# A change to a kernel

A Trainium2 kernel in raw Bass. Each change is traced through the code before it is run; then its result is given, and at the end why.

## The inputs

The reference program's inputs, by name, type and shape:

~~~text
x: float32 [6250, 128]
src: int32 [100000]
dst: int32 [100000]
edge_attr_16: float32 [100000, 16]
L0_gnn_Wq: float32 [128, 128]
L0_gnn_Wk: float32 [128, 128]
L0_gnn_Wv: float32 [128, 128]
L0_gnn_W0: float32 [128, 128]
L0_gnn_ln1_g: float32 [128]
L0_gnn_ln1_b: float32 [128]
L0_gnn_fc1_w: float32 [128, 512]
L0_gnn_fc1_b: float32 [512]
L0_gnn_fc2_w: float32 [512, 128]
L0_gnn_fc2_b: float32 [128]
L0_gnn_ln2_g: float32 [128]
L0_gnn_ln2_b: float32 [128]
L1_gnn_req_emb: float32 [1, 16]
L1_gnn_W1f: float32 [160, 128]
L1_gnn_b1f: float32 [128]
L1_gnn_W2f: float32 [128, 128]
L1_gnn_b2f: float32 [128]
L1_gnn_W1b: float32 [160, 128]
L1_gnn_b1b: float32 [128]
L1_gnn_W2b: float32 [128, 128]
L1_gnn_b2b: float32 [128]
L1_gnn_Wu: float32 [128, 128]
L1_gnn_bu: float32 [128]
L1_gnn_eps: float32 [1]
~~~

## The kernel

This version passes the check below. Parts that the changes do not touch are left out, as marked.

~~~python
from contextlib import ExitStack
import concourse.bass as bass
from concourse import mybir
F32 = mybir.dt.float32
BF16 = mybir.dt.bfloat16
I32 = mybir.dt.int32
ALU = mybir.AluOpType
ACT = mybir.ActivationFunctionType
AX_X = mybir.AxisListType.X
ds = bass.ds
P = 128
N = 6250
D = 128
E = 100000
H = 8
# ... lines 16 to 18 left out
EA = 16
HALF = E // 2
# ... lines 21 to 23 left out
TILES = N // NT
# ... lines 25 to 28 left out
VT = 2 * TILES
AW = DH + 1
RW = H * AW
G0 = 17
CH0 = G0 * P
QUADS = ((0, 4), (4, 4), (8, 3), (11, 3), (14, 3))
NQ = len(QUADS)
PVA = 9
HW = H * G0
# ... lines 38 to 59 stand in the diff
def gnn_kernel(nc, x, src, dst, ea, wq, wk, wv, w0, ln1g, ln1b, fc1w, fc1b, fc2w, fc2b, ln2g, ln2b,
               req, w1f, b1f, w2f, b2f, w1b, b1b, w2b, b2b, wu, bu, eps, out):
    with ExitStack() as ctx:
        def dram(name, shape, dt):
            return nc.dram_tensor(name, shape, dt, kind="Internal").ap()
        def sb(name, shape, dt=F32):
            return ctx.enter_context(nc.sbuf_tensor(name, shape, dt))
        def sem(name):
            return ctx.enter_context(nc.semaphore(name))
# ... lines 69 to 73 left out
        d1 = dram("d1", (ALL1,), F32)
        i1 = dram("i1", (ALL1,), I32)
        ea1 = dram("ea1", (ALL1, EA), F32)
        first1 = dram("first1", (NB,), F32)
        tabs = [dram(f"tab{l}", ((TE0, TE1)[l], 5), I32) for l in range(2)]
        negs = [dram(f"neg{l}", ((TE0, TE1)[l],), F32) for l in range(2)]
        keeps = dram("keeps", (TE0,), F32)
        ways = dram("ways", (TE1, 2), F32)
        xs = sb("xs", [P, TILES * D])
# ... lines 83 to 89 stand in the diff
        fc1_sb = sb("fc1_sb", [P, FF])
        fc2_sb = sb("fc2_sb", [P, FC, D])
        fc1b_sb = sb("fc1b_sb", [P, FC])
        rows = sb("rows", [P, 5, D])
        w1x = sb("w1x", [P, 2 * D])
        w1blk = sb("w1blk", [KE + 1, 2 * EN])
# ... lines 96 to 101 left out
        bucol = sb("bucol", [P, 1])
        dbu = sb("dbu", [2, D])
        epsc = sb("epsc", [P, 1])
        eps_ln = sb("eps_ln", [P, 1])
        tab_sb = [sb(f"tab_sb{l}", [1, 5 * (TE0, TE1)[l]], I32) for l in range(2)]
# ... lines 107 to 114 stand in the diff
        ARENA = 37400
        arena = sb("arena", [P, ARENA])
        top = [0]
        def carve(n, start=None):
            if start is not None:
                top[0] = start
            a = arena[:, top[0]:top[0] + n]
            top[0] += n
            assert top[0] <= ARENA, top[0]
            return a
# ... lines 125 to 172 left out
        cum = carve(VT)
        spos = carve(VT)
        hotv = carve(VT)
        col = carve(8)
# ... lines 177 to 187 left out
        nTx = carve(GRP * P)
        res2 = carve(GRP * D)
        yst = carve(GRP * 2 * D)
# ... lines 191 to 212 stand in the diff
        s_pre = sem("s_pre"); s_dst_out = sem("s_dst_out"); s_prev = sem("s_prev"); s_pen = sem("s_pen")
        s_cnt = sem("s_cnt"); s_ac = sem("s_ac"); s_seg = sem("s_seg"); s_tab = sem("s_tab"); s_tabo = sem("s_tabo")
        s_tabi = sem("s_tabi"); s_arr = sem("s_arr"); s_ea = sem("s_ea"); s_eac = sem("s_eac"); s_dv = sem("s_dv")
        s_wq = sem("s_wq"); s_init = sem("s_init"); s_bank = sem("s_bank"); s_xcp = sem("s_xcp"); s_wu = sem("s_wu");
        l_ld = [sem(f"l_ld{k}") for k in range(2)]
        l_ix = [sem(f"l_ix{k}") for k in range(2)]
        l_g = [[sem(f"l_g{u}_{k}") for k in range(NQ)] for u in range(2)]
        l_hot = sem("l_hot"); l_hT = sem("l_hT"); l_st = sem("l_st"); l_q = sem("l_q"); l_prod = sem("l_prod")
        l_pq = sem("l_pq"); l_pqc = sem("l_pqc"); l_penl = sem("l_penl"); l_dcr = sem("l_dcr")
        l_ml = sem("l_ml"); l_lr = sem("l_lr"); l_xy = sem("l_xy"); l_cd = sem("l_cd"); l_d = sem("l_d"); l_e = sem("l_e")
        l_pva = sem("l_pva"); l_pvb = sem("l_pvb"); l_agg = sem("l_agg"); l_rsc = sem("l_rsc"); l_acc = sem("l_acc")
        l_over = sem("l_over")
        n_a = sem("n_a"); n_aTp = sem("n_aTp"); n_aT = sem("n_aT"); n_emb = sem("n_emb")
        n_v = [sem(f"n_v{k}") for k in range(3)]
        n_s = [sem(f"n_s{k}") for k in range(3)]
        n_h1 = sem("n_h1"); n_hTp = sem("n_hTp")
        n_hT = sem("n_hT"); n_f1 = sem("n_f1"); n_f1s = sem("n_f1s"); n_f2 = sem("n_f2")
        n_h1c = sem("n_h1c"); n_x1 = sem("n_x1"); n_x1c = sem("n_x1c"); n_xTp = sem("n_xTp"); n_xT = sem("n_xT")
# ... lines 231 to 236 stand in the diff
        m_hid = sem("m_hid"); m_con = sem("m_con"); m_agg = sem("m_agg"); m_acc = sem("m_acc")
        f_o = sem("f_o"); f_r = sem("f_r"); f_x = sem("f_x"); f_tp = sem("f_tp"); f_var = sem("f_var"); f_sd = sem("f_sd")
        f_out = sem("f_out"); f_dma = sem("f_dma"); s_first = sem("s_first")
# ... lines 240 to 242 left out
        v3 = lambda a, b: a.rearrange("p (b c) -> p b c", b=b)
        def bases(eng, *pairs):
            for s_, lag in pairs:
                eng.sem_inc(s_, BASE - lag)
        def counter(eng, name, start):
            c = eng.alloc_register(name)
            eng.reg_mov(c, start)
            return c
# ... lines 251 to 255 left out
        def passes3(eng, one_pass, between=None):
            one_pass(0, None, None)
            one_pass(1, 0, None)
            if between:
                between()
            with eng.Fori(0, GROUPS - 2) as i:
# ... lines 262 to 267 stand in the diff
            def link(ins, apart=False):
                ins.then_inc(s_, 1)
                eng.reg_add(made, made, 1)
                if apart:
                    eng.wait_ge(s_, 1)
                eng.wait_ge(s_, made)
            return link
        @block.sync
        def _(sp):
# ... lines 277 to 320 left out
            def store_table(l):
                sp.wait_ge(s_tab, l + 1)
                rows_ = (TE0, TE1)[l]
# ... lines 324 to 340 left out
            def load_chunk(chunk, u):
                off = sp.value_load(tab_sb[0][0:1, ds(5 * chunk, 1)], min_val=0, max_val=E)
                sp.dma_start(v3(idx, 2)[:, u, :], i0[ds(off, CH0)].rearrange("(p g) -> p g", g=G0)).then_inc(l_ix[u], 16)
                sp.dma_start(v3(dcol, 2)[:, u, :], d0[ds(off + 1, CH0)].rearrange("(p g) -> p g", g=G0)).then_inc(l_ld[u], 16)
                for k in range(2):
                    sp.dma_start(v3(pen, 4)[:, 2 * u + k, :],
                                 pen0[ds(off + k * G0, CH0)].rearrange("(p g) -> p g", g=G0)).then_inc(l_ld[u], 16)
            def next_chunk(chunk, u):
                sp.wait_ge(s_arr, 16 * 6)
                sp.wait_ge(l_d, used)
                load_chunk(chunk, u)
                sp.reg_add(used, used, 1)
# ... lines 353 to 359 stand in the diff
            with sp.Fori(0, n0) as i:
                for u in range(2):
                    next_chunk(i * 2 + (u + 3), 1 - u)
# ... lines 363 to 365 left out
            sp.dma_start(way_sb[:, :], ways.rearrange("(a e) f -> a (e f)", a=1).to_broadcast([P, 2 * TE1])).then_inc(s_tabi, 16)
# ... lines 367 to 372 left out
                sp.wait_ge(n_yo, 32 * i + 32)
                sp.sem_inc(n_yfree, 1)
            sp.wait_ge(s_eac, 32)
# ... lines 376 to 412 stand in the diff
        def _(pool):
            g = nc.gpsimd
            g.memset(ident[:, :], 0.0).then_inc(s_const, 1)
            g.memset(ones[:, :], 1.0).then_inc(s_const, 1)
            pool.wait_ge(s_const, 2)
# ... lines 418 to 424 stand in the diff
            g.affine_select(out=fill, in_=fill, compare_op=ALU.not_equal, fill=-BIG, base=-1,
                            pattern=[[0, FW]], channel_multiplier=1).then_inc(s_pool, 1)
            pool.wait_ge(s_pool, 2)
            g.memset(fill[0:1, :], -1.0).then_inc(s_pool, 1)
            g.iota(iota_e, [[2, 64]], base=0, channel_multiplier=0, allow_small_or_imprecise_dtypes=True).then_inc(s_pool, 1)
            g.iota(thr, [[1, TILES]], base=0, channel_multiplier=0, allow_small_or_imprecise_dtypes=True).then_inc(s_pool, 1)
            pool.wait_ge(s_x, 16)
# ... lines 432 to 455 left out
            landed = counter(pool, "landed", 16)
# ... lines 457 to 492 left out
            pool.wait_ge(n_yo, 32 * GROUPS)
            pool.wait_ge(m_buf, 4)
            pool.reg_mov(slot_free, BASE - 1)
# ... lines 496 to 502 stand in the diff
                pool.wait_ge(m_agg, slot_free)
                for k, (s0, n) in enumerate(PIECES):
                    for t in range(s0, s0 + n):
                        g.indirect_dma_start(yg_s[:, u, t, :], None, y_tab,
                                             bass.IndirectOffsetOnAxis(ap=v3(idx1, 2)[:, u, t:t + 1], axis=0)).then_inc(m_g[u][k], 16)
# ... lines 508 to 513 stand in the diff
                gather_edges(1)
# ... lines 515 to 520 stand in the diff
            a = nc.scalar
            row = lambda t: t.rearrange("(a n) -> a n", a=1)
            act.dma_start(w0_sb[:, :], w0).then_inc(s_w2, 16)
            act.dma_start(fc1_sb[:, :], fc1w).then_inc(s_w2, 16)
            act.dma_start(fc2_sb[:, :, :], fc2w.rearrange("(c p) d -> p c d", p=P)).then_inc(s_w2, 16)
            act.dma_start(fc1b_sb[:, :], fc1b.rearrange("(c p) -> p c", p=P), allow_slow_non_contiguous=True).then_inc(s_w2, 16)
            for k, t in enumerate((ln1g, ln1b, fc2b, ln2g, ln2b)):
                act.dma_start(rows[:, k, :], row(t).to_broadcast([P, D])).then_inc(s_w2, 16)
            for k, (w, b) in enumerate(((w1f, b1f), (w1b, b1b))):
                act.dma_start(w1x[:, k * D:(k + 1) * D], w[0:D, :]).then_inc(s_w2, 16)
                act.dma_start(w1r[:, k * D:(k + 1) * D], w[D + EA:D + 2 * EA, :]).then_inc(s_w2, 16)
                act.dma_start(b1row[:, k * D:(k + 1) * D], row(b)).then_inc(s_w2, 16)
            for k, w in enumerate((w2f, w2b, wu)):
                act.dma_start(w2wu[:, k * D:(k + 1) * D], w).then_inc(s_w2, 16)
            act.dma_start(bucol[:, :], bu.rearrange("(p a) -> p a", a=1)).then_inc(s_w2, 16)
# ... lines 536 to 542 stand in the diff
            act.dma_start(b2col[:, 0:1], b2f.rearrange("(p a) -> p a", a=1)).then_inc(s_w2, 16)
            act.dma_start(b2col[:, 1:2], b2b.rearrange("(p a) -> p a", a=1)).then_inc(s_w2, 16)
            act.sem_inc(s_kvst, 1)
            tiles1 = v3(dsti.bitcast(BF16)[:, 0:2 * EQ], 2)[0:EP, 1, :]
            def act_first(new, old):
# ... lines 548 to 552 left out
                if old is not None:
# ... lines 554 to 556 left out
                    for t in range(GRP):
                        last = a.activation(cmpb[0:EP, (2 * t + 1) * EQ:(2 * t + 2) * EQ], tiles1, ACT.Sign,
                                            bias=thr[0:EP, ds(old * GRP + t, 1)], scale=-1.0,
                                            accum_out=cnt[0:EP, ds(old * GRP + (TILES + t), 1)])
                    last.then_inc(s_ac, 1)
                    act.wait_ge(s_ac, old + 1)
            passes(act, act_first)
# ... lines 564 to 572 stand in the diff
            act.wait_ge(s_init, 3)
            n0 = act.value_load(iters_sb[0:1, 0:1], min_val=1, max_val=ITERS0)
            bases(act, (l_st, 0), (l_pqc, 0), (l_e, 0), (l_rsc, 0), (l_penl, 0), (l_dcr, 1))
            last_ = counter(act, "act_last", BASE)
            now = counter(act, "act_now", BASE + 1)
            quad_ = counter(act, "act_quad", BASE + 1)
            landed_ = counter(act, "act_landed", 48)
            rows_ = contrib[:, H:].rearrange("p (g h w) -> p g h w", g=G0, h=H)
# ... lines 581 to 586 left out
            def act_hot(u, k):
# ... lines 588 to 591 left out
                if k >= NQ - 2:
                    at = (2 * u + k - (NQ - 2)) * P
# ... lines 594 to 598 left out
            def act_edges(u, new, old):
# ... lines 600 to 604 left out
                if old is not None:
                    into = act.value_load(tab_sb[0][0:1, ds(5 * old + 2, 1)], min_val=0, max_val=TILES * RW)
# ... lines 607 to 635 left out
            def relu(new, c):
                act.wait_ge(n_f1, new * FC + (c + 1))
                a.activation(v3(ffT, FC)[:, c, :], bank(4 + 2 * (c % 2), 2)[:, 0:GRP * P], ACT.Relu,
                             bias=fc1b_sb[:, c:c + 1]).then_inc(n_f1s, 1)
            def act_pass(new, mid, old):
# ... lines 641 to 658 left out
                if old is not None:
# ... lines 660 to 664 left out
                    a.activation(yst, bank(4, 3)[:, 0:GRP * 2 * D], ACT.Copy).then_inc(n_ys, 1)
# ... lines 666 to 668 left out
            a.activation(mark[:, 3:4], eps_ln[:, :], ACT.Copy).then_inc(m_buf, 1)
            act.wait_ge(m_buf, 4)
# ... lines 671 to 681 stand in the diff
                a.activation(dcr1, v3(dcol1, 2)[:, u, :], ACT.Identity, bias=nj[1][:, ds(chunk, 1)]).then_inc(m_dcr, 1)
# ... lines 683 to 720 stand in the diff
            tp = nc.tensor.transpose
            pe.wait_ge(s_const, 5)
# ... lines 723 to 742 left out
            passes(pe, pe_first)
            pe.wait_ge(s_cnt, 1)
# ... lines 745 to 751 stand in the diff
                last = tp(bank(0)[:, k * D:(k + 1) * D], w2wu[:, k * D:(k + 1) * D], ident[:, :])
            last.then_inc(s_wmm, 1)
# ... lines 754 to 757 left out
            pe.wait_ge(s_wcp, 1)
# ... lines 759 to 767 left out
            last_ = counter(pe, "pe_last", BASE)
            now = counter(pe, "pe_now", BASE + 1)
# ... lines 770 to 772 left out
            def hot_T(u, k):
                s0, n = QUADS[k]
                to = bank(2 + (u + k) % 2)
# ... lines 776 to 780 left out
                if k >= NQ - 2:
                    at = 2 * u + k - (NQ - 2)
# ... lines 783 to 889 left out
            pe.sem_inc(n_xTp, 1)
            passes3(pe, pe_pass)
# ... lines 892 to 972 stand in the diff
            tt, ts = v.tensor_tensor, v.tensor_scalar
            link = linker(dve, s_dv)
            v.memset(xs[96:P, :], 0.0).then_inc(s_zero, 1)
            v.memset(ps[:, :], 0.0).then_inc(s_bank, 1)
            v.memset(w1blk[:, :], 0.0).then_inc(s_blk, 1)
            v.memset(reql[:, :], 0.0).then_inc(s_blk, 1)
            v.memset(b2col[:, :], 0.0).then_inc(s_blk, 1)
# ... lines 980 to 1022 left out
            def chunk_table(l):
                nv, size, rows_ = ((TILES, CH0, TE0), (NB, -W, TE1))[l]
# ... lines 1025 to 1037 left out
                link(ts(nch[:, 0:nv], nch[:, 0:nv], -MAGIC, float(l), ALU.add, ALU.add))
                link(v.tensor_tensor_scan(cum[:, 0:nv], ones[:, 0:nv], nch[:, 0:nv], 0.0, op0=ALU.mult, op1=ALU.add))
                step = float(W if l else CH0)
# ... lines 1041 to 1047 stand in the diff
                c = lambda n: col[0:rows_, n:n + 1]
                which, below, off, tile, way = (c(n) for n in range(5))
                link(ts(hotv[0:rows_, 0:nv], cum[0:rows_, 0:nv], k, 0.0, ALU.is_le, ALU.add, accum_out=which))
# ... lines 1051 to 1061 left out
                link(ts(below, which, float(nv), float(2 * E), ALU.is_ge, ALU.mult))
                link(tt(off, off, below, ALU.add))
                link(ts(off, off, float(end), None, ALU.min))
# ... lines 1065 to 1071 stand in the diff
                    ts(entry[:, 3:4], way, float(EN), None, ALU.mult)
                    ts(tbe[0:rows_, 5:6], off, -1.0, None, ALU.mult)
                    ts(tbe[0:rows_, 7:8], way, -1.0, 1.0, ALU.mult, ALU.add)
                    link(v.tensor_copy(tbe[0:rows_, 8:9], way))
                else:
# ... lines 1077 to 1080 left out
                    ts(entry[:, 3:4], which, 0.0, None, ALU.mult)
                    ts(entry[:, 4:5], which, 0.0, None, ALU.mult)
                    link(ts(tbe[0:rows_, 5:6], tile, -float(NT), None, ALU.mult))
# ... lines 1084 to 1090 stand in the diff
            dve.wait_ge(s_init, 3)
            dve.wait_ge(s_wcp, 4)
            n0 = dve.value_load(iters_sb[0:1, 0:1], min_val=1, max_val=ITERS0)
            bases(dve, (l_hot, 0), (l_pq, 0), (l_prod, -2), (l_ml, 0), (l_xy, 0), (l_d, 0), (l_pva, 0), (l_pvb, 0), (l_acc, 0))
            last_ = counter(dve, "dve_last", BASE)
            now = counter(dve, "dve_now", BASE + 1)
            quad_ = counter(dve, "dve_quad", BASE + 3)
            landed_ = counter(dve, "dve_landed", 48)
# ... lines 1099 to 1102 left out
            rows_ = contrib[:, H:].rearrange("p (g h w) -> p g h w", g=G0, h=H)
# ... lines 1104 to 1113 left out
            def scores(u, k):
                s0, n = QUADS[k]
# ... lines 1116 to 1121 left out
                done = v.tensor_reduce(sco_s[:, u, :].rearrange("p (h g) -> p g h", h=H)[:, s0:s0 + n, :],
# ... lines 1123 to 1126 left out
            def dve_edges(u, new, old):
# ... lines 1128 to 1164 left out
                if old is not None:
                    dve.wait_ge(l_rsc, last_)
                    at = atmp.rearrange("p (h w) -> p h w", h=H)
# ... lines 1168 to 1204 left out
            def dve_pass(new, mid, old):
                xg = lambda at: v3(xs[:, ds(at * (GRP * D), GRP * D)], GRP)
                if new is not None:
                    sums = acc0[:, ds(new * (GRP * RW), GRP * RW)].rearrange("p (t h w) -> p t h w", t=GRP, h=H)
# ... lines 1209 to 1244 left out
            dve.wait_ge(n_x1c, GROUPS + 1)
            dve.wait_ge(m_pool, 2)
            v.memset(mark[:, 0:1], 0.0).then_inc(m_buf, 2)
# ... lines 1248 to 1335 stand in the diff
        'L1_gnn_W2b', 'L1_gnn_b2b', 'L1_gnn_Wu', 'L1_gnn_bu', 'L1_gnn_eps']
_OUTS = [((6250, 128), 'float32')]
def kernel(**inputs):
# ... lines 1339 to 1355 left out
~~~

## The check

Each version is built for the chip and then run in the instruction-level simulator with its race detector on. The run must end, and the outputs must be finite and agree with the reference within bounds. A version can fail by a data race, a semaphore race, a deadlock, NaN or inf, wrong values, a read of memory that it has not written, or a refusal by the build. The simulator fills memory that was never written with NaN and refuses most reads of bytes that still belong to an earlier tile.

## Change 1, to the kernel above

~~~diff
--- before.py
+++ after.py
@@ -38,22 +38,25 @@
 TE0 = 104
 ITERS0 = (-(-E // CH0) + TILES - 1) // 2
 assert 2 * ITERS0 + 3 <= TE0 <= P
-W = 160
-W2 = W // 2
+W = P
+G1 = 14
+CH1 = G1 * P
 NW = N + W
-BLK = -(-HALF // CH0)
+BLK = -(-HALF // CH1)
 NB = 2 * BLK
-BASE1 = BLK * CH0
+BASE1 = BLK * CH1
 END1 = BASE1 + HALF
-ALL1 = (NB + 1) * CH0
-TE1 = 104
-ITERS1 = (NB + N // W) // 2
-assert 2 * ITERS1 + 3 <= TE1 <= P
-EG = 6
+ALL1 = (NB + 1) * CH1
+TE1 = 112
+ITERS1 = (NB + N // W - 2) // 2
+assert 2 * ITERS1 + 7 <= TE1 <= P
+EG = 7
 KE = EG * EA
+KR = KE - EA
 EN = EG * D
-PIECES = ((0, 6), (6, 6), (12, 5))
+PIECES = ((0, 4), (4, 3), (7, 4), (11, 3))
 NP_ = len(PIECES)
+NE = G1 // EG
 MAGIC = 1.5 * 2 ** 23
 BASE = 8
 EP, EQ = 125, 400
@@ -83,7 +86,6 @@
         ident = sb("ident", [P, P])
         iota_row = sb("iota_row", [P, P])
         iota_col = sb("iota_col", [P, 1])
-        iota_w = sb("iota_w", [P, W])
         ones = sb("ones", [P, P])
         wqkv = sb("wqkv", [P, 3 * D])
         w0_sb = sb("w0_sb", [P, D])
@@ -107,8 +109,8 @@
         iters_sb = sb("iters_sb", [1, 4], I32)
         nj = [sb(f"nj{l}", [P, (TE0, TE1)[l]]) for l in range(2)]
         way_sb = sb("way_sb", [P, 2 * TE1])
-        eat = sb("eat", [P, 2 * EG * NP_ * EA])
-        eaT = sb("eaT", [KE + 1, 2 * NP_ * P])
+        eat = sb("eat", [P, 2 * G1 * EA])
+        eaT = sb("eaT", [KE + 1, 2 * NE * P])
         keep = sb("keep", [P, TE0])
         mark = sb("mark", [P, 4])
         reql_one = sb("reql_one", [1, KE + 1])
@@ -191,22 +193,23 @@
         acc1 = carve(2 * NW)
         deg = carve(NW)
         assert top[0] <= small
-        yg = carve(2 * G0 * D, 0)
-        hot1 = carve(2 * G0 * W)
+        yg = carve(2 * G1 * D, 0)
+        hot1 = carve(2 * G1 * W)
         hsum = carve(2 * W)
+        hred = carve(7 * W)
         sel = carve(4)
-        idx1 = carve(2 * G0).bitcast(I32)
-        dcol1 = carve(2 * G0)
-        dcr1 = carve(G0)
+        idx1 = carve(2 * G1).bitcast(I32)
+        dcol1 = carve(2 * G1)
+        dcr1 = carve(G1)
         outT = carve(W)
-        fout = carve(2 * 2 * D)
-        norm3 = [carve(n) for n in (2 * 6, 2 * 2, 2, 2)]
+        fout = carve(2 * D)
+        norm3 = [carve(n) for n in (6, 2, 1, 1)]
         assert top[0] <= (TILES + 1) * RW + 8000
         ps = ctx.enter_context(nc.psum_tensor("ps", [P, 8 * 512], F32))
         def bank(b, n=1):
             return ps[:, b * 512:(b + n) * 512]
         s_zero = sem("s_zero"); s_const = sem("s_const"); s_pool = sem("s_pool")
-        s_w = sem("s_w"); s_w2 = sem("s_w2"); s_blk = sem("s_blk"); s_x = sem("s_x"); s_dst = sem("s_dst")
+        s_w = sem("s_w"); s_w2 = sem("s_w2"); s_w3 = sem("s_w3"); s_blk = sem("s_blk"); s_x = sem("s_x"); s_dst = sem("s_dst")
         s_wmm = sem("s_wmm"); s_wcp = sem("s_wcp")
         s_xTp = sem("s_xTp"); s_xT = sem("s_xT"); s_q = sem("s_q"); s_kv = sem("s_kv")
         s_qs = sem("s_qs"); s_kvst = sem("s_kvst"); s_kvo = sem("s_kvo"); s_kvfree = sem("s_kvfree");
@@ -231,6 +234,7 @@
         n_y = sem("n_y"); n_ys = sem("n_ys"); n_yo = sem("n_yo"); n_yfree = sem("n_yfree")
         m_pool = sem("m_pool"); m_buf = sem("m_buf")
         m_ld = [sem(f"m_ld{k}") for k in range(2)]
+        m_at = [sem(f"m_at{k}") for k in range(2)]
         m_ix = [sem(f"m_ix{k}") for k in range(2)]
         m_g = [[sem(f"m_g{u}_{k}") for k in range(NP_)] for u in range(2)]
         m_dcr = sem("m_dcr"); m_sel = sem("m_sel"); m_hot = sem("m_hot"); m_eTp = sem("m_eTp"); m_eT = sem("m_eT"); m_u = sem("m_u")
@@ -262,6 +266,14 @@
                 one_pass(i + 2, i + 1, i)
             one_pass(None, GROUPS - 1, GROUPS - 2)
             one_pass(None, None, GROUPS - 1)
+        def passes4(eng, one_pass, n):
+            for c in range(4):
+                one_pass(c % 2, *(c - k if c >= k else None for k in range(4)))
+            with eng.Fori(0, n) as i:
+                for u in range(2):
+                    one_pass(u, *(i * 2 + (u + 4 - k) for k in range(4)))
+            for c in range(3):
+                one_pass(c % 2, *(n * 2 + (c + 4 - k) if k > c else None for k in range(4)))
         def linker(eng, s_):
             made = eng.alloc_register("made")
             eng.reg_mov(made, 0)
@@ -353,7 +365,7 @@
             load_chunk(0, 0)
             load_chunk(1, 1)
             sp.wait_ge(s_ea, 16 * 10)
-            sp.dma_start(first1.rearrange("(b c) -> b c", c=1), d1[0:NB * CH0].rearrange("(b c) -> b c", c=CH0)[:, 0:1], allow_slow_non_contiguous=True).then_inc(s_first, 16)
+            sp.dma_start(first1.rearrange("(b c) -> b c", c=1), d1[0:NB * CH1].rearrange("(b c) -> b c", c=CH1)[:, 0:1], allow_slow_non_contiguous=True).then_inc(s_first, 16)
             sp.wait_ge(s_first, 16)
             sp.dma_start(first[:, 0:NB], first1.rearrange("(a b) -> a b", a=1).to_broadcast([P, NB])).then_inc(s_first, 16)
             next_chunk(2, 0)
@@ -376,37 +388,49 @@
             sp.wait_ge(s_tabi, 96)
             sp.wait_ge(m_buf, 4)
             n1 = sp.value_load(iters_sb[0:1, 1:2], min_val=1, max_val=ITERS1)
-            spent = counter(sp, "spent", BASE + 3 + 6)
+            spent = counter(sp, "spent", BASE + NP_)
+            copied = counter(sp, "copied", BASE + 1)
+            prepared = counter(sp, "prepared", BASE + 1)
             made = counter(sp, "made", BASE + 1)
             stored = counter(sp, "stored", 32)
             sp.sem_inc(f_dma, 32)
             eat_s = v3(eat, 2)
+            def offset(chunk):
+                return sp.value_load(tab_sb[1][0:1, ds(5 * chunk, 1)], min_val=0, max_val=NB * CH1)
+            def load_attr(chunk, u):
+                off = offset(chunk)
+                sp.dma_start(eat_s[:, u, :], ea1[ds(off, CH1), :].rearrange("(p g) f -> p (g f)", g=G1)).then_inc(m_at[u], 16)
             def load_edges(chunk, u):
-                off = sp.value_load(tab_sb[1][0:1, ds(5 * chunk, 1)], min_val=0, max_val=NB * CH0)
-                sp.dma_start(v3(idx1, 2)[:, u, :], i1[ds(off, CH0)].rearrange("(p g) -> p g", g=G0)).then_inc(m_ix[u], 16)
-                sp.dma_start(v3(dcol1, 2)[:, u, :], d1[ds(off, CH0)].rearrange("(p g) -> p g", g=G0)).then_inc(m_ld[u], 16)
-                sp.dma_start(eat_s[:, u, 0:G0 * EA], ea1[ds(off, CH0), :].rearrange("(p g) f -> p (g f)", g=G0)).then_inc(m_ld[u], 16)
-            def next_edges(chunk, u):
+                off = offset(chunk)
+                sp.dma_start(v3(idx1, 2)[:, u, :], i1[ds(off, CH1)].rearrange("(p g) -> p g", g=G1)).then_inc(m_ix[u], 16)
+                sp.dma_start(v3(dcol1, 2)[:, u, :], d1[ds(off, CH1)].rearrange("(p g) -> p g", g=G1)).then_inc(m_ld[u], 16)
+            def next_attr(chunk, u):
                 sp.wait_ge(s_eac, 32)
-                sp.wait_ge(m_hid, spent)
-                load_edges(chunk, u)
-                sp.reg_add(spent, spent, 6)
-            def store_rows(old, w):
-                base = sp.value_load(tab_sb[1][0:1, ds(5 * old + 1, 1)], min_val=0, max_val=N - W)
-                sp.wait_ge(f_out, made)
-                sp.wait_ge(f_dma, stored)
-                sp.dma_start(out[ds(base, W), :].rearrange("(h p) d -> p h d", p=W2), fout.rearrange("p (u h d) -> p u h d", u=2, h=2)[0:W2, w]).then_inc(f_dma, 16)
-                sp.reg_add(made, made, 1)
-                sp.reg_add(stored, stored, 16)
+                sp.wait_ge(m_eT, copied)
+                load_attr(chunk, u)
+                sp.reg_add(copied, copied, 1)
+            def sp_msgs(u, new, a_, b_, c_):
+                if new is not None:
+                    next_attr(new + 3, 1 - u)
+                    sp.wait_ge(s_eac, 32)
+                    sp.wait_ge(m_hid, spent)
+                    sp.wait_ge(m_dcr, prepared)
+                    load_edges(new + 2, u)
+                    sp.reg_add(spent, spent, NP_)
+                    sp.reg_add(prepared, prepared, 1)
+                if c_ is not None:
+                    base = sp.value_load(tab_sb[1][0:1, ds(5 * c_ + 1, 1)], min_val=0, max_val=N - W)
+                    sp.wait_ge(f_out, made)
+                    sp.wait_ge(f_dma, stored)
+                    sp.dma_start(out[ds(base, W), :], v3(fout, 2)[:, 1 - u, :]).then_inc(f_dma, 16)
+                    sp.reg_add(made, made, 1)
+                    sp.reg_add(stored, stored, 16)
+            load_attr(0, 0)
+            load_attr(1, 1)
             load_edges(0, 0)
             load_edges(1, 1)
-            next_edges(2, 0)
-            store_rows(0, 0)
-            with sp.Fori(0, n1) as i:
-                for u in range(2):
-                    next_edges(i * 2 + (u + 3), 1 - u)
-                    store_rows(i * 2 + (u + 1), 1 - u)
-            store_rows(n1 * 2 + 1, 1)
+            next_attr(2, 0)
+            passes4(sp, sp_msgs, n1)
             sp.wait_ge(n_yo, 32 * GROUPS)
             sp.wait_ge(f_dma, stored)
         @block.gpsimd
@@ -418,7 +442,6 @@
             g.affine_select(out=ident[:, :], in_=ident[:, :], compare_op=ALU.not_equal, fill=1.0, base=0,
                             pattern=[[-1, P]], channel_multiplier=1).then_inc(s_const, 1)
             g.iota(iota_row[:, :], [[1, P]], base=0, channel_multiplier=0, allow_small_or_imprecise_dtypes=True).then_inc(s_const, 1)
-            g.iota(iota_w[:, :], [[1, W]], base=0, channel_multiplier=0, allow_small_or_imprecise_dtypes=True)
             g.iota(iota_col[:, :], [[0, 1]], base=0, channel_multiplier=1, allow_small_or_imprecise_dtypes=True).then_inc(s_const, 1)
             g.memset(fill, 0.0).then_inc(s_pool, 1)
             pool.wait_ge(s_pool, 1)
@@ -496,7 +519,7 @@
             pool.reg_mov(landed, 16)
             pool.wait_ge(s_tabi, 96)
             n1 = pool.value_load(iters_sb[0:1, 1:2], min_val=1, max_val=ITERS1)
-            yg_s = yg.rearrange("p (u g d) -> p u g d", u=2, g=G0)
+            yg_s = yg.rearrange("p (u g d) -> p u g d", u=2, g=G1)
             def gather_edges(u):
                 pool.wait_ge(m_buf, 4)
                 pool.wait_ge(m_ix[u], landed)
@@ -508,6 +531,9 @@
                 pool.reg_add(slot_free, slot_free, 1)
             gather_edges(0)
             gather_edges(1)
+            pool.reg_add(landed, landed, 16)
+            gather_edges(0)
+            gather_edges(1)
             with pool.Fori(0, n1):
                 pool.reg_add(landed, landed, 16)
                 gather_edges(0)
@@ -515,6 +541,7 @@
             pool.reg_add(landed, landed, 16)
             pool.wait_ge(m_buf, 4)
             pool.wait_ge(m_ix[0], landed)
+            pool.wait_ge(m_ix[1], landed)
             g.memset(mark[:, 1:2], 0.0)
         @block.scalar
         def _(act):
@@ -536,7 +563,7 @@
             act.dma_start(epsc[:, :], row(eps).to_broadcast([P, 1])).then_inc(s_w2, 16)
             act.wait_ge(s_blk, 3)
             for k, w in enumerate((w1f, w1b)):
-                for t in range(EG):
+                for t in range(EG - 1):
                     act.dma_start(w1blk[t * EA:(t + 1) * EA, k * EN + t * D:k * EN + (t + 1) * D],
                                   w[D:D + EA, :]).then_inc(s_w2, 16)
             act.dma_start(reql[:, KE:KE + 1], req.rearrange("a f -> f a"), allow_slow_non_contiguous=True).then_inc(s_w2, 16)
@@ -564,9 +591,12 @@
             act.wait_ge(s_wmm, 1)
             a.activation(w2u[:, 0:2 * D], bank(0)[:, 0:2 * D], ACT.Copy).then_inc(s_wcp, 1)
             act.wait_ge(s_wmm, 2)
-            a.activation(w1blk[KE:KE + 1, :].rearrange("p (k g d) -> p k g d", k=2, g=EG),
-                         bank(1)[KE:KE + 1, 0:2 * D].rearrange("p (k d) -> p k d", k=2)[:, :, None, :].to_broadcast([1, 2, EG, D]),
+            a.activation(w1blk[KR:KE + 1, :].rearrange("p (k g d) -> p k g d", k=2, g=EG),
+                         bank(1)[KR:KE + 1, 0:2 * D].rearrange("p (k d) -> p k d", k=2)[:, :, None, :].to_broadcast([KE + 1 - KR, 2, EG, D]),
                          ACT.Copy).then_inc(s_wcp, 1)
+            act.wait_ge(s_wcp, 2)
+            for k, w in enumerate((w1f, w1b)):
+                act.dma_start(w1blk[KR:KE, (k + 1) * EN - D:(k + 1) * EN], w[D:D + EA, :]).then_inc(s_w3, 16)
             act.wait_ge(s_wmm, 3)
             a.activation(w2u[:, 0:2 * D], bank(2)[:, 0:2 * D], ACT.Copy).then_inc(s_wcp, 1)
             a.activation(dbu[:, :], bank(3)[0:2, 0:D], ACT.Copy).then_inc(s_wcp, 1)
@@ -671,11 +701,14 @@
             act.wait_ge(s_tabi, 96)
             n1 = act.value_load(iters_sb[0:1, 1:2], min_val=1, max_val=ITERS1)
             bases(act, (m_eT, 0), (m_con, 0), (m_dcr, 0), (m_sel, 0), (f_r, 0), (f_sd, 0))
+            prev = counter(act, "act_prev", BASE - 1)
+            older = counter(act, "act_older", BASE - 2)
+            third = counter(act, "act_third", BASE + 3)
             act.reg_mov(last_, BASE)
             act.reg_mov(now, BASE + 1)
-            act.reg_mov(landed_, 32)
-            mixed_ = counter(act, "act_mixed", BASE + 5)
-            yg_s = yg.rearrange("p (u g d) -> p u g d", u=2, g=G0)
+            act.reg_mov(landed_, 16)
+            mixed_ = counter(act, "act_mixed", BASE + 1)
+            yg_s = yg.rearrange("p (u g d) -> p u g d", u=2, g=G1)
             def act_rows(chunk, u, before):
                 act.wait_ge(m_ld[u], landed_)
                 act.wait_ge(m_hot, before)
@@ -683,38 +716,41 @@
                 a.activation(v3(sel, 2)[:, u, :], way_sb[:, ds(chunk * 2, 2)], ACT.Copy).then_inc(m_sel, 1)
             def act_attr(u, made_):
                 act.wait_ge(m_eTp, made_)
-                a.activation(v3(eaT, 2)[0:KE, u, :], bank(3)[0:KE, 0:NP_ * P], ACT.Copy).then_inc(m_eT, 1)
+                a.activation(v3(eaT, 2)[0:KE, u, :], bank(4)[0:KE, 0:NE * P], ACT.Copy).then_inc(m_eT, 1)
             def act_relu(u, k):
                 s0, n = PIECES[k]
                 act.wait_ge(m_hid, mixed_)
                 a.activation(yg_s[:, u, s0:s0 + n, :], yg_s[:, u, s0:s0 + n, :], ACT.Relu).then_inc(m_con, 1)
-                act.reg_add(mixed_, mixed_, 2)
-            def act_msgs(u, new, old):
-                w = 1 - u
+                act.reg_add(mixed_, mixed_, 1)
+            def act_msgs(u, new, a_, b_, c_):
                 if new is not None:
                     act_relu(u, 0)
-                    act_rows(new + 1, w, now)
                     act_relu(u, 1)
-                if old is not None:
-                    act.wait_ge(f_o, last_)
-                    a.activation(outT, bank(6)[:, 0:W], ACT.Relu, bias=bucol[:, :]).then_inc(f_r, 1)
-                    act.wait_ge(f_var, last_)
-                    a.activation(norm3[2][0:W2], v3(norm3[1], 2)[0:W2, :, 1], ACT.Sqrt, bias=eps_ln[0:W2, :]).then_inc(f_sd, 1)
-                act.reg_add(last_, last_, 1)
-                act.reg_add(now, now, 1)
-                if new is not None:
-                    act_attr(w, now)
+                    if u:
+                        act.reg_add(landed_, landed_, 16)
+                    act_rows(new + 1, 1 - u, now)
                     act_relu(u, 2)
+                    act_relu(u, 3)
+                    act_attr(u, third)
+                if b_ is not None:
+                    act.wait_ge(f_o, prev)
+                    if c_ is not None:
+                        act.wait_ge(f_tp, older)
+                    a.activation(outT, bank(4)[:, NE * P:NE * P + W], ACT.Relu, bias=bucol[:, :]).then_inc(f_r, 1)
+                if c_ is not None:
+                    act.wait_ge(f_var, older)
+                    a.activation(norm3[2], norm3[1][:, 1:2], ACT.Sqrt, bias=eps_ln[:, :]).then_inc(f_sd, 1)
+                for c in (now, prev, older, third):
+                    act.reg_add(c, c, 1)
             act_rows(0, 0, last_)
             act_attr(0, now)
-            act_msgs(0, 0, None)
-            act.reg_add(landed_, landed_, 32)
-            act_msgs(1, 1, 0)
-            with act.Fori(0, n1) as i:
-                act_msgs(0, i * 2 + 2, i * 2 + 1)
-                act.reg_add(landed_, landed_, 32)
-                act_msgs(1, i * 2 + 3, i * 2 + 2)
-            act_msgs(0, None, n1 * 2 + 1)
+            act.reg_add(now, now, 1)
+            act_attr(1, now)
+            act.reg_mov(now, BASE + 1)
+            passes4(act, act_msgs, n1)
+            act.wait_ge(m_buf, 4)
+            act.wait_ge(m_ld[1], landed_)
+            a.activation(mark[:, 2:3], eps_ln[:, :], ACT.Copy)
         @block.tensor
         def _(pe):
             mm = nc.tensor.matmul
@@ -745,7 +781,7 @@
             pe.wait_ge(s_ac, GROUPS)
             pe.wait_ge(s_kvst, GROUPS + 1)
             mm(bank(7)[:, 0:VT], ones[0:EP, :], cnt[0:EP, 0:VT]).then_inc(s_seg, 1)
-            pe.wait_ge(s_w2, 16 * (9 + 6 + 5 + 2 * EG + 3))
+            pe.wait_ge(s_w2, 16 * (9 + 6 + 5 + 2 * (EG - 1) + 3))
             pe.wait_ge(s_blk, 5)
             pe.wait_ge(s_qs, GROUPS + 1)
             for k in range(2):
@@ -892,81 +928,79 @@
             pe.wait_ge(n_ys, GROUPS + 1)
             mm(bank(7)[0:1, 0:1], ones[:, 0:1], ones[:, 0:1]).then_inc(m_buf, 1)
             pe.wait_ge(m_buf, 4)
+            pe.wait_ge(s_w3, 32)
             pe.wait_ge(s_tabi, 96)
             n1 = pe.value_load(iters_sb[0:1, 1:2], min_val=1, max_val=ITERS1)
             bases(pe, (m_eTp, 0), (m_u, 0), (m_agg, 0), (f_o, 0), (f_tp, 0))
             pe.reg_mov(last_, BASE)
             pe.reg_mov(now, BASE + 1)
-            block_ = counter(pe, "pe_block", BASE + 1)
+            prev = counter(pe, "pe_prev", BASE - 1)
+            older = counter(pe, "pe_older", BASE - 2)
+            ahead = counter(pe, "pe_ahead", BASE + 2)
+            third = counter(pe, "pe_third", BASE + 3)
             piece_ = counter(pe, "pe_piece", BASE + 1)
-            landed_ = counter(pe, "pe_landed", 32)
+            landed_ = counter(pe, "pe_landed", 16)
             eat_s, eaT_s = v3(eat, 2), v3(eaT, 2)
-            yg_s = yg.rearrange("p (u g d) -> p u g d", u=2, g=G0)
-            hot1_s = hot1.rearrange("p (u g n) -> p u g n", u=2, g=G0)
+            yg_s = yg.rearrange("p (u g d) -> p u g d", u=2, g=G1)
+            hot1_s = hot1.rearrange("p (u g n) -> p u g n", u=2, g=G1)
             def attr_T(u):
-                pe.wait_ge(m_ld[u], landed_)
-                for k in range(NP_):
-                    last = tp(bank(3)[0:KE, k * P:(k + 1) * P], eat_s[:, u, k * KE:(k + 1) * KE], ident[:, :])
+                pe.wait_ge(m_at[u], landed_)
+                for k in range(NE):
+                    last = tp(bank(4)[0:KE, k * P:(k + 1) * P], eat_s[:, u, k * KE:(k + 1) * KE], ident[:, :])
                 last.then_inc(m_eTp, 1)
             def attr(u, j, way):
-                s0, n = PIECES[j // 2]
-                a0 = 3 * (j % 2)
-                cols = (min(n, a0 + 3) - a0) * D
-                if j == 0:
-                    pe.wait_ge(m_eT, now)
-                pe.wait_ge(m_hid, block_)
-                mm(bank(j % 3)[:, 0:cols], eaT_s[:, u, (j // 2) * P:(j // 2 + 1) * P], w1blk[:, ds(way + a0 * D, cols)]).then_inc(m_u, 1)
-                pe.reg_add(block_, block_, 1)
-            def messages(u, k):
-                s0, n = PIECES[k]
-                pe.wait_ge(m_con, piece_)
-                for t in range(s0, s0 + n):
-                    last = mm(bank(4 + u)[:, 0:W], yg_s[:, u, t, :], hot1_s[:, u, t, :], start=(t == 0), stop=(t == G0 - 1))
-                pe.reg_add(piece_, piece_, 1)
-                return last
-            def pe_msgs(u, new, old):
+                s0, n = PIECES[j]
+                k, a0 = divmod(s0, EG)
+                mm(bank(j)[:, 0:n * D], eaT_s[:, u, k * P:(k + 1) * P], w1blk[:, ds(way + a0 * D, n * D)]).then_inc(m_u, 1)
+            def pe_msgs(u, new, a_, b_, c_):
                 w = 1 - u
                 if new is not None:
-                    way = pe.value_load(tab_sb[1][0:1, ds(5 * new + 3, 1)], min_val=0, max_val=EN)
-                    attr(u, 0, way)
-                    attr(u, 1, way)
-                    attr(u, 2, way)
+                    way = pe.value_load(tab_sb[1][0:1, ds(5 * (new + 1) + 3, 1)], min_val=0, max_val=EN)
                     pe.wait_ge(m_hot, now)
                     pe.wait_ge(m_sel, now)
-                    mm(bank(4 + u)[0:2, W:2 * W], v3(sel, 2)[:, u, :], v3(hsum, 2)[:, u, :])
-                    messages(u, 0)
-                    attr(u, 3, way)
-                if old is not None:
-                    base = pe.value_load(tab_sb[1][0:1, ds(5 * old + 1, 1)], min_val=0, max_val=N - W)
+                    mm(bank(6 + u)[0:2, W:2 * W], v3(sel, 2)[:, u, :], v3(hsum, 2)[:, u, :])
+                    for k, (s0, n) in enumerate(PIECES):
+                        pe.wait_ge(m_con, piece_)
+                        for t in range(s0, s0 + n):
+                            last = mm(bank(6 + u)[:, 0:W], yg_s[:, u, t, :], hot1_s[:, u, t, :], start=(t == 0), stop=(t == G1 - 1))
+                        if k == NP_ - 1:
+                            last.then_inc(m_agg, 1)
+                        if k == 0:
+                            pe.wait_ge(m_eT, ahead)
+                        attr(w, k, way)
+                        pe.reg_add(piece_, piece_, 1)
+                if a_ is not None:
+                    base = pe.value_load(tab_sb[1][0:1, ds(5 * a_ + 1, 1)], min_val=0, max_val=N - W)
                     pe.wait_ge(m_acc, last_)
-                    to = bank(6)[:, 0:W]
+                    if new is not None:
+                        pe.wait_ge(m_eT, third)
+                    to = bank(4)[:, NE * P:NE * P + W]
                     mm(to, w2u[:, 0:D], acc1[:, ds(base, W)], start=True, stop=False)
                     mm(to, w2u[:, D:2 * D], acc1[:, ds(base + NW, W)], start=False, stop=False)
                     mm(to, w2u[:, 2 * D:3 * D], xs[:, ds(base, W)], start=False, stop=False)
                     mm(to, dbu[:, :], deg[0:2, ds(base, W)], start=False, stop=True).then_inc(f_o, 1)
-                if new is not None:
-                    attr(u, 4, way)
-                    messages(u, 1)
-                if old is not None:
-                    pe.wait_ge(f_x, last_)
-                    for h in range(2):
-                        last = tp(bank(7)[0:W2, h * D:(h + 1) * D], outT[:, h * W2:(h + 1) * W2], ident[:, :])
-                    last.then_inc(f_tp, 1)
-                if new is not None:
-                    attr(u, 5, way)
+                if b_ is not None:
+                    pe.wait_ge(f_x, prev)
+                    if c_ is not None:
+                        pe.wait_ge(f_out, older)
+                    tp(bank(5)[:, 0:D], outT, ident[:, :]).then_inc(f_tp, 1)
+                if new is not None:
+                    if u:
+                        pe.reg_add(landed_, landed_, 16)
+                    pe.wait_ge(m_eT, third)
                     attr_T(w)
-                    messages(u, 2).then_inc(m_agg, 1)
-                pe.reg_add(last_, last_, 1)
-                pe.reg_add(now, now, 1)
+                for c in (last_, now, prev, older, ahead, third):
+                    pe.reg_add(c, c, 1)
             attr_T(0)
-            pe_msgs(0, 0, None)
-            pe.reg_add(landed_, landed_, 32)
-            pe_msgs(1, 1, 0)
-            with pe.Fori(0, n1) as i:
-                pe_msgs(0, i * 2 + 2, i * 2 + 1)
-                pe.reg_add(landed_, landed_, 32)
-                pe_msgs(1, i * 2 + 3, i * 2 + 2)
-            pe_msgs(0, None, n1 * 2 + 1)
+            way = pe.value_load(tab_sb[1][0:1, 3:4], min_val=0, max_val=EN)
+            pe.wait_ge(m_eT, now)
+            for j in range(NP_):
+                attr(0, j, way)
+            attr_T(1)
+            pe.reg_add(landed_, landed_, 16)
+            pe.wait_ge(m_eT, ahead)
+            attr_T(0)
+            passes4(pe, pe_msgs, n1)
         @block.vector
         def _(dve):
             v = nc.vector
@@ -1041,7 +1075,7 @@
                 link(tt(nch[:, 0:nv], cum[:, 0:nv], nch[:, 0:nv], ALU.subtract))
                 link(ts(nch[:, 0:nv], nch[:, 0:nv], -step, None, ALU.mult))
                 link(tt(spos[:, 0:nv], spos[:, 0:nv], nch[:, 0:nv], ALU.add))
-                link(ts(col[0:1, 0:1], cum[0:1, nv - 1:nv], -2.0, None, ALU.add))
+                link(ts(col[0:1, 0:1], cum[0:1, nv - 1:nv], (-2.0, -4.0)[l], None, ALU.add))
                 link(ts(hotv[0:1, 0:64], iota_e[0:1, :], col[0:1, 0:1], 0.0, ALU.is_lt, ALU.add, accum_out=col[0:1, 1:2]))
                 link(v.tensor_copy(iters_sb[0:1, l:l + 1], col[0:1, 1:2]))
                 k = iota_col[0:rows_, :]
@@ -1065,7 +1099,7 @@
                 entry = tbe[0:rows_, 0:5].bitcast(I32)
                 if l:
                     link(ts(way, which, float(BLK), None, ALU.is_ge))
-                    ts(entry[:, 0:1], which, float(CH0), None, ALU.mult)
+                    ts(entry[:, 0:1], which, float(CH1), None, ALU.mult)
                     ts(entry[:, 1:2], off, float(N - W), None, ALU.min)
                     v.scalar_tensor_tensor(entry[:, 2:3], way, float(NW), off, ALU.mult, ALU.add)
                     v.tensor_copy(entry[:, 4:5], off)
@@ -1084,7 +1118,7 @@
             chunk_table(0)
             dve.sem_inc(s_tab, 1)
             dve.wait_ge(s_tabi, 48)
-            dve.wait_ge(s_w2, 16 * (23 + 2 * EG))
+            dve.wait_ge(s_w2, 16 * (23 + 2 * (EG - 1)))
             link(ts(epsc[:, :], epsc[:, :], 1.0, None, ALU.add))
             ts(w2u[:, 2 * D:3 * D], w2wu[:, 2 * D:3 * D], epsc[:, :], None, ALU.mult).then_inc(s_wu, 1)
             dve.wait_ge(s_wu, 1)
@@ -1248,88 +1282,68 @@
             dve.wait_ge(m_buf, 4)
             dve.wait_ge(s_tabi, 96)
             n1 = dve.value_load(iters_sb[0:1, 1:2], min_val=1, max_val=ITERS1)
-            bases(dve, (m_hot, 0), (m_hid, -3), (m_acc, 0), (f_x, 0), (f_var, 0), (f_out, 0))
+            bases(dve, (m_hot, 0), (m_hid, 0), (m_acc, 0), (f_x, 0), (f_var, 0), (f_out, 0))
             dve.reg_mov(last_, BASE)
             dve.reg_mov(now, BASE + 1)
+            prev = counter(dve, "dve_prev", BASE - 1)
+            older = counter(dve, "dve_older", BASE - 2)
             block_ = counter(dve, "dve_block", BASE + 1)
-            piece6 = counter(dve, "dve_piece6", 16 * 6)
-            piece5 = counter(dve, "dve_piece5", 16 * 5)
+            piece4 = counter(dve, "dve_piece4", 16 * 4)
+            piece3 = counter(dve, "dve_piece3", 16 * 3)
             stored = counter(dve, "dve_stored", 16)
-            yg_s = yg.rearrange("p (u g d) -> p u g d", u=2, g=G0)
-            hot1_s = hot1.rearrange("p (u g n) -> p u g n", u=2, g=G0)
-            dve.reg_mov(landed_, 32)
-            def dve_hot(u, made_):
-                dve.wait_ge(m_ld[u], landed_)
-                dve.wait_ge(m_dcr, made_)
-                link(tt(hot1_s[:, u, :, :], iota_w[:, None, :].to_broadcast([P, G0, W]), dcr1[:, :, None].to_broadcast([P, G0, W]),
+            yg_s = yg.rearrange("p (u g d) -> p u g d", u=2, g=G1)
+            hot1_s = hot1.rearrange("p (u g n) -> p u g n", u=2, g=G1)
+            half = lambda n: hred[:, 0:n * W]
+            def dve_hot(u):
+                dve.wait_ge(m_dcr, now)
+                link(tt(hot1_s[:, u, :, :], iota_row[:, None, :].to_broadcast([P, G1, W]), dcr1[:, :, None].to_broadcast([P, G1, W]),
                         ALU.is_equal))
-                v.tensor_reduce(v3(hsum, 2)[:, u, :], hot1_s[:, u, :, :].rearrange("p g n -> p n g"), AX_X, ALU.add).then_inc(m_hot, 1)
+                rows_of = lambda t, n: hot1[:, (u * G1 + t) * W:(u * G1 + t + n) * W]
+                link(tt(half(7), rows_of(0, 7), rows_of(7, 7), ALU.add))
+                link(tt(half(3), half(3), hred[:, 3 * W:6 * W], ALU.add))
+                link(tt(half(1), half(1), hred[:, W:2 * W], ALU.add))
+                link(tt(half(1), half(1), hred[:, 2 * W:3 * W], ALU.add))
+                tt(v3(hsum, 2)[:, u, :], half(1), hred[:, 6 * W:7 * W], ALU.add).then_inc(m_hot, 1)
             def hidden_rows(u, j):
-                s0, n = PIECES[j // 2]
-                a0 = 3 * (j % 2)
-                n = min(n, a0 + 3) - a0
-                if j % 2 == 0:
-                    dve.wait_ge(m_g[u][j // 2], piece6 if PIECES[j // 2][1] == 6 else piece5)
+                s0, n = PIECES[j]
+                dve.wait_ge(m_g[u][j], piece4 if n == 4 else piece3)
                 dve.wait_ge(m_u, block_)
-                rows_ = yg_s[:, u, s0 + a0:s0 + a0 + n, :]
-                tt(rows_, v3(bank(j % 3)[:, 0:n * D], n), rows_, ALU.add).then_inc(m_hid, 1)
+                rows_ = yg_s[:, u, s0:s0 + n, :]
+                tt(rows_, v3(bank(j)[:, 0:n * D], n), rows_, ALU.add).then_inc(m_hid, 1)
                 dve.reg_add(block_, block_, 1)
-            def dve_msgs(u, new, old):
+            def dve_msgs(u, new, a_, b_, c_):
                 w = 1 - u
                 if new is not None:
-                    hidden_rows(u, 0)
-                    hidden_rows(u, 1)
-                if old is not None:
-                    base = dve.value_load(tab_sb[1][0:1, ds(5 * old + 1, 1)], min_val=0, max_val=N - W)
-                    into = dve.value_load(tab_sb[1][0:1, ds(5 * old + 2, 1)], min_val=0, max_val=2 * NW - W)
-                    at = dve.value_load(tab_sb[1][0:1, ds(5 * old + 4, 1)], min_val=0, max_val=N)
+                    dve_hot(u)
+                    for j in range(NP_):
+                        hidden_rows(u, j)
+                    if u:
+                        dve.reg_add(piece4, piece4, 16 * 4)
+                        dve.reg_add(piece3, piece3, 16 * 3)
+                if c_ is not None:
+                    dve.wait_ge(f_tp, older)
+                    link(v.bn_stats(norm3[0], bank(5)[:, 0:D]), apart=True)
+                    v.bn_aggr(norm3[1], norm3[0]).then_inc(f_var, 1)
+                if b_ is not None:
+                    base = dve.value_load(tab_sb[1][0:1, ds(5 * b_ + 1, 1)], min_val=0, max_val=N - W)
+                    dve.wait_ge(f_r, prev)
+                    tt(outT, outT, xs[:, ds(base, W)], ALU.add).then_inc(f_x, 1)
+                if a_ is not None:
+                    into = dve.value_load(tab_sb[1][0:1, ds(5 * a_ + 2, 1)], min_val=0, max_val=2 * NW - W)
+                    at = dve.value_load(tab_sb[1][0:1, ds(5 * a_ + 4, 1)], min_val=0, max_val=N)
                     dve.wait_ge(m_agg, last_)
                     sums, degs = acc1[:, ds(into, W)], deg[0:2, ds(at, W)]
-                    tt(sums, sums, bank(4 + w)[:, 0:W], ALU.add)
-                    tt(degs, degs, bank(4 + w)[0:2, W:2 * W], ALU.add).then_inc(m_acc, 1)
-                if new is not None:
-                    hidden_rows(u, 2)
-                    hidden_rows(u, 3)
-                if old is not None:
-                    dve.wait_ge(f_r, last_)
-                    tt(outT, outT, xs[:, ds(base, W)], ALU.add).then_inc(f_x, 1)
-                if new is not None:
-                    hidden_rows(u, 4)
-                if old is not None:
-                    dve.wait_ge(f_tp, last_)
-                    for h in range(2):
-                        done = v.bn_stats(norm3[0][0:W2, h * 6:(h + 1) * 6], bank(7)[0:W2, h * D:(h + 1) * D])
-                    link(done, apart=True)
-                    for h in range(2):
-                        done = v.bn_aggr(norm3[1][0:W2, 2 * h:2 * h + 2], norm3[0][0:W2, h * 6:(h + 1) * 6])
-                    done.then_inc(f_var, 1)
-                if new is not None:
-                    dve_hot(w, now)
-                if old is not None:
-                    dve.wait_ge(f_sd, last_)
+                    tt(sums, sums, bank(6 + w)[:, 0:W], ALU.add)
+                    tt(degs, degs, bank(6 + w)[0:2, W:2 * W], ALU.add).then_inc(m_acc, 1)
+                if c_ is not None:
+                    dve.wait_ge(f_sd, older)
                     dve.wait_ge(f_dma, stored)
-                    link(v.reciprocal(norm3[3][0:W2], norm3[2][0:W2]))
-                    for h in range(2):
-                        done = ts(fout[0:W2, (2 * w + h) * D:(2 * w + h + 1) * D], bank(7)[0:W2, h * D:(h + 1) * D],
-                                  norm3[1][0:W2, 2 * h:2 * h + 1], norm3[3][0:W2, h:h + 1], ALU.subtract, ALU.mult)
-                    done.then_inc(f_out, 1)
+                    link(v.reciprocal(norm3[3], norm3[2]))
+                    ts(v3(fout, 2)[:, w, :], bank(5)[:, 0:D], norm3[1][:, 0:1], norm3[3], ALU.subtract, ALU.mult).then_inc(f_out, 1)
                     dve.reg_add(stored, stored, 16)
-                if new is not None:
-                    hidden_rows(u, 5)
-                dve.reg_add(last_, last_, 1)
-                dve.reg_add(now, now, 1)
-            dve_hot(0, now)
-            dve.reg_add(now, now, 1)
-            dve_msgs(0, 0, None)
-            dve.reg_add(landed_, landed_, 32)
-            dve_msgs(1, 1, 0)
-            with dve.Fori(0, n1) as i:
-                dve.reg_add(piece6, piece6, 16 * 6)
-                dve.reg_add(piece5, piece5, 16 * 5)
-                dve_msgs(0, i * 2 + 2, i * 2 + 1)
-                dve.reg_add(landed_, landed_, 32)
-                dve_msgs(1, i * 2 + 3, i * 2 + 2)
-            dve_msgs(0, None, n1 * 2 + 1)
+                for c in (last_, now, prev, older):
+                    dve.reg_add(c, c, 1)
+            passes4(dve, dve_msgs, n1)
 _INS = ['x', 'src', 'dst', 'edge_attr_16', 'L0_gnn_Wq', 'L0_gnn_Wk', 'L0_gnn_Wv', 'L0_gnn_W0', 'L0_gnn_ln1_g',
         'L0_gnn_ln1_b', 'L0_gnn_fc1_w', 'L0_gnn_fc1_b', 'L0_gnn_fc2_w', 'L0_gnn_fc2_b', 'L0_gnn_ln2_g', 'L0_gnn_ln2_b',
         'L1_gnn_req_emb', 'L1_gnn_W1f', 'L1_gnn_b1f', 'L1_gnn_W2f', 'L1_gnn_b2f', 'L1_gnn_W1b', 'L1_gnn_b1b',
~~~

### Trace

1. The diff, in order.
- Constants: W=128, G1=14, CH1=1792, BLK=28, NB=56, TE1=112, EG=7, KE=112, KR=96, EN=896, PIECES of 4,3,4,3 groups, NE=2.
- SBUF: `iota_w` goes; `eat`, `eaT`, `yg`, `hot1`, `fout` and `norm3` are resized; `hred` is new. Semaphores `s_w3` and `m_at` are new.
- `passes4`: software pipeline over chunks new, a_, b_, c_.
- SP: `load_attr` and `load_edges` split; stores go to c_.
- Pool: two more prologue gathers and a final wait.
- ACT: `w1blk` rows 96..112 filled, then DMA under `s_w3`; `act_msgs` reordered; bank 4 holds both edge transposes (cols 0..255) and the final sum (cols 256..383).
- PE: attr in banks 0..3, bank 4 shared, bank 5 for the row transpose, banks 6 and 7 for aggregates.
- DVE: tree sum for `hsum`, new block order. Table: -4 and CH1.

2. Trips. `passes4` runs 0..3, then 2n passes, then three tail passes; new ends at 2n+3. The tail at c=0 gives a_=2n+3, b_=2n+2, c_=2n+1. ITERS1=(56+48-2)//2=51, so the highest table index is new+3=2n+6=108, under 112. The -4 matches four prologue chunks.

3. Sizes. The arena part is 3584+3584+256+896+4+28+28+14+128+256+10 = 8788 words, below the assert. `n * D` is at most 512, one bank. `way + a0*D + cols` is at most 896+512+384=1792, the width of `w1blk`. The ACT write starts at partition 96 and covers 17 rows. Its DMA waits `s_wcp` 2 and PE waits `s_w3` 32. The fill of `eaT` row 112 is in left-out lines and cannot be judged.

4. `m_at` and `m_eT`. Chunk k makes `m_eTp` and `m_eT` 9+k. SP's load of chunk new+3 waits 10+new, so chunk new+1 has left that slot. PE `landed_`: 16, 16, 32 in the prologue, 32 in pass 0 (chunk 3), 48 in pass 1 (chunk 4). Each matches the loads on `m_at[w]`. ACT in pass p copies chunk p+2 under `third`=11+p; PE then transposes chunk p+3 after `m_eT` >= 11+p. Consistent.

5. Edges. `load_edges(new+2)` waits `m_hid` 12+4·new and `m_dcr` 9+new; the first implies that every gather piece landed. Pool `landed` is 16, 16, 32, 32, then ends at 16(n+3), equal to n+3 loads in each slot. ACT's final `landed_` is also 16(n+3). `slot_free` for chunk 2 is 9, the aggregate of chunk 0.

6. Could `sel` or `hot1` be overwritten early? ACT writes `sel` slot 1-u after two relus, hence after `m_hid` of chunk new, hence after attr matmuls which PE issued behind the old `sel` matmul. The Trainium skill states that matmuls complete in program order. DVE rewrites `hot1` slot u after having waited `m_agg` for chunk new-2 one pass before. Both close. `hred` holds seven rows: 0..2 += 3..5, then rows 1, 2 and 6 are added, every dependent read linked.

7. Banks 0..3: `attr(w,k)` follows `m_con` piece k, which follows DVE's read of bank k. Banks 6/7: PE's next write of a slot follows `m_acc` of the previous pass. Bank 5: `tp(bank(5)...)` waits `f_out` older, the last DVE read.

8. acc1: can DVE in pass p+1 change sums that PE still reads for chunk p-1? From pass 3, `f_tp` older comes behind PE's a_ block; in pass 2, `f_r` implies `f_o`. It closes.

9. Deadlock? In pass p DVE waits `f_tp` (PE pass p-1), `f_r` prev (ACT pass p, needing PE pass p-1), and `m_agg` from p-1. PE then gets `m_acc`. ACT gets `f_var`, DVE `f_sd`, PE `f_out`. Each wait points backwards. SP's store: `f_dma` starts at 32; DVE's third wait is 48, the first store done. No cycle.

10. Bank 4, steady state. PE writes `to` for chunk p-1 after `m_acc` 8+p. DVE reaches that only behind `dve.wait_ge(f_r, prev)`, so ACT has read chunk p-2. ACT's eT copy is covered by `m_eT` third. Conversely ACT reads the sum of chunk p-2 in pass p after `act_attr(u, third)`, which waits for the transposes of chunk p+2 from PE pass p-1. So `attr_T` following `f_o` in PE pass p-1 is complete. Ordered.

11. Bank 4, last new pass and first tail pass. PE in pass 2n+3 has new set: it signals `f_o` for chunk 2n+2, does `tp(bank(5)[:, 0:D], ...)` with `f_tp` for chunk 2n+1, then `attr_T(w)` of chunk 2n+6 into bank 4, cols 0..255, partitions 0..111. ACT in pass 2n+4 has new=None, so `act_attr` is skipped. Does anything else order its read behind that transpose?
- It waits `f_o` >= prev = 7+(2n+4), met by chunk 2n+2, before `attr_T`.
- It waits `f_tp` >= older = 6+(2n+4), met by chunk 2n+1, the transpose directly before `attr_T`.
- Then `a.activation(outT, bank(4)[:, NE * P:NE * P + W], ...)` reads bank 4, all quadrants.

12. Reverse direction: does PE wait for that read before `attr_T`? Its waits are `m_hot` and `m_sel` now, `m_con` piece_, `m_eT` ahead, `m_acc` last_ (implying `f_r` only for chunk 2n+1), `f_x` prev, `f_out` older, `m_eT` third (a copy from ACT pass 2n+3) and `m_at[w]`. None needs `f_r` of chunk 2n+2. The two are unordered in both directions. With chunk 2n+6's attributes already in SBUF, which is likely because they were requested early in that pass, the same `f_tp` event releases ACT while PE goes straight into its transposes, so they overlap in time.

13. The bytes are disjoint (cols 0..255 against 256..383). The Trainium skill's PSUM page says TensorE writing and ScalarE reading one bank and quadrant at once is PSUM_COLLISION even at disjoint columns. The guard at `if new is not None: pe.wait_ge(m_eT, third)` before `to` handles exactly such a pair.

14. Weighing: counters, sizes and slot reuse close. The remaining fault is the last `attr_T` into bank 4 against ACT's first tail read, unordered on every schedule and near-simultaneous in the expected one. It would be met late, with values otherwise right. The forecast is a PSUM bank conflict; the doubt is whether the pair is reported when its columns are disjoint.

Verdict before the run: it fails with a data race (chance of passing: 35 in 100).

### Result

The version failed with a data race.

~~~text
PsumBankConflict: PSUM bank conflict (core 0): Activation READ(ps) and the earlier PE WRITE(ps) both use PSUM bank 4, partitions 0-31, and nothing orders them: the earlier instruction is PE instruction #6702 and engine Activation is only synchronized with PE instructions through #6700.
Prior Instruction I-3869 :  PE Matmult out=[dt.float32@ps_set+2176:[[4096, 112], [1, 128]]] in=[dt.float32@ident_set:[[128, 128], [1, 128]], dt.float32@eat_set+112:[[448, 128], [1, 112]]] start_tensor_calc=True stop_tensor_calc=True is_transpose=True tile_size=(128, 128) tile_position=(0, 0)  update:S[m_eTp]++1
Current Instruction I-2241 : ACT Activation wait:S[f_tp]>=R[Activation_act_older] out=[dt.float32@arena_set+8394:[[37400, 128], [1, 128]]] in=[dt.float32@ps_set+2304:[[4096, 128], [1, 128]], dt.float32@bucol_set:[[1, 128], [1, 1]], 1, 0] func=ActivationFunctionType.Relu  update:S[f_r]++1
~~~

## Trying a fix

Steps 11 and 12 found this: Matmult I-3869, PE #6702, is the second transpose of chunk 2n+6, at `ps` offset 2176 in bank 4; Activation I-2241 reads 2304 there behind `f_tp`, ordered only through #6700. ACT must wait for that `m_eTp`, in the first tail pass alone.

~~~diff
--- before.py
+++ after.py
@@ -735,4 +735,6 @@
                 if b_ is not None:
                     act.wait_ge(f_o, prev)
+                    if new is None and a_ is not None:
+                        act.wait_ge(m_eTp, third)
                     if c_ is not None:
                         act.wait_ge(f_tp, older)
~~~

In pass 2n+4 `third` is 11+2n+4 = 2n+15, the count chunk 2n+6 gives `m_eTp`, so ACT reads after both transposes. Those need only ACT pass 2n+3 or earlier, so no cycle forms. Later tail passes have `a_` None and skip a count that never comes. In the tail PE's next write to bank 4 follows `m_acc`, hence `f_r`. Left-out lines and a later hidden fault remain the risk. Chance of passing: 85 in 100.

The patched version passed the check.

The run confirms that the added wait closes the conflict and lets the drain end; the patched version was not run on a chip. It cures the fault: ACT's read in the first tail pass now really follows PE's last two edge transposes. It gives up one overlap there, between that read and a prefetch which nothing copies afterwards. No further place to mend shows in the printed lines.

## Why change 1 failed

The rule that decides the case is that accesses by two engines to one bank and quadrant need an order even on disjoint columns; the Trainium skill's PSUM page gives it. Before the change the edge transposes had bank 3 and the final sum bank 6, so no such pair arose. A run on a chip could come out wrong: that page gives PSUM_COLLISION and wrong read data when the accesses overlap.

The trace in hindsight. The forecast before the run was right, and steps 11 and 12 decided it. Recounted, chunk 2n+2 gives `f_o` 2n+11 and chunk 2n+1 gives `f_tp` 2n+10, as step 11 states.

The result settles step 14's doubt: the pair is reported although the columns are disjoint. Step 3 left the fill of `eaT` row 112 open because its lines are left out; the patched version passes without touching it. Step 12's closeness in time was an estimate, not run on a chip.

To carry over. When a software pipeline puts two products in one PSUM bank, check the first drain pass: a wait that sits under `if new is not None` may be the only order between a prefetch write issued in the last full pass and another engine's read of that bank.
